# A change to a kernel

A Trainium2 kernel in raw Bass. Each change is traced through the code before it is run; then its result is given, and at the end why.

## The inputs

From the reference program:

~~~python
kernel_name = 'mk_hybrid_d1_jaxref_r8_5f1b7d'
~~~

The reference program's inputs, by name, type and shape:

~~~text
L0_attn_a_x: float32 [8, 512, 128]
L0_attn_a_w_qkv: float32 [128, 384]
L0_attn_a_b_qkv: float32 [384]
L0_attn_a_w_out: float32 [128, 128]
L0_attn_a_b_out: float32 [128]
L0_attn_a_ln_g: float32 [128]
L0_attn_a_ln_b: float32 [128]
L0_attn_b_Wq: float32 [128, 128]
L0_attn_b_Wk: float32 [128, 128]
L0_attn_b_Wv: float32 [128, 128]
L0_attn_b_Wo: float32 [128, 128]
L0_ffn_Wr: float32 [8, 128]
L0_ffn_br: float32 [8]
L0_ffn_W1: float32 [8, 512, 128]
L0_ffn_b1: float32 [8, 512]
L0_ffn_W2: float32 [8, 128, 512]
L0_ffn_b2: float32 [8, 128]
L0_ffn_ln_w: float32 [128]
L0_ffn_ln_b: float32 [128]
~~~

## The kernel

This version passes the check below. Parts that the changes do not touch are left out, as marked.

~~~python
from contextlib import ExitStack
import concourse.bass as bass
import concourse.mybir as mybir
from concourse.alu_op_type import AluOpType as ALU
F32 = mybir.dt.float32
F32R = mybir.dt.float32r
BF16 = mybir.dt.bfloat16
U32 = mybir.dt.uint32
ACT = mybir.ActivationFunctionType
AX = mybir.AxisListType
P = 128
B, L, D = 8, 512, 128
T = L // P
NH, HD = 16, 8
HS = 32
NG = NH // 4
E, F = 8, 512
FT = F // P
J = E * FT
RG = 3
RP = 5
PW = 1280
LAG = 6
NEG = -3.0e38
SCALE = float(HD) ** -0.5
K_OFF = [0, 512, 1024, 896]
K_BANK = [(3, 0), (4, 0), (5, 0), (4, 384)]
Q_BANK = [(1, 384), (2, 0), (1, 0), (0, 0)]
BY_ACT = {1: [0], 2: [0, 2, 5, 6]}
BY_DVE = {1: [1, 2, 3, 4, 5, 6, 7], 2: [1, 3, 4, 7]}
PER = {}
def at(name, n, k):
    return PER[name] * n + k
def mix_done(r, e):
    for name, experts in (("act", BY_ACT[r]), ("dve", BY_DVE[r])):
        if e in experts:
            return f"r{r}_mix_{name}", experts.index(e) + 1
def build(nc, x, out, w):
    ctx = ExitStack()
    with ctx:
        def sb(name, shape, dt=F32):
            return ctx.enter_context(nc.sbuf_tensor(name, shape, dt))
        S = {}
        def sem(name, per):
            S[name] = ctx.enter_context(nc.semaphore(name))
            PER[name] = per
        def wait(eng, name, n, k):
            v = at(name, n, k)
            if not isinstance(v, int) or v > 0:
                eng.wait_ge(S[name], v)
        def settle(eng):
            eng.nop(nofuse=True)
        ident = sb("ident", [P, P])
        head_mask = sb("head_mask", [P, P])
        causal = sb("causal", [P, L])
        ident_b = sb("ident_b", [P, P], BF16)
        later = sb("later", [P, P], BF16)
        expert_id = sb("expert_id", [P, T, 2, E])
        minus_half = sb("minus_half", [P, T])
        base_e = sb("base_e", [P, T])
        low_rows = sb("low_rows", [P, 2])
        max_rows = sb("max_rows", [P, 2])
        pick = sb("pick", [2 * E, E, P], F32R)
        w1h, w1l = sb("w1h", [P, J * P], F32R), sb("w1l", [P, J * P], F32R)
        w2h, w2l = sb("w2h", [P, J * P], F32R), sb("w2l", [P, J * P], F32R)
        b1 = sb("b1", [P, J])
        b2 = sb("b2", [2 * E, D])
        wsh, wsl = sb("wsh", [P, 2, NG * P], F32R), sb("wsl", [P, 2, NG * P], F32R)
        wvh, wvl = sb("wvh", [P, D], F32R), sb("wvl", [P, D], F32R)
        wo = sb("wo", [P, D])
        wqkv = sb("wqkv", [P, 3 * D])
        wout = sb("wout", [P, D])
        wr_parts = sb("wr_parts", [P, 2, E], F32R)
        bkv = sb("bkv", [P, 2 * D])
        bout = sb("bout", [P, D])
# ... lines 76 to 79 left out
        x1, x2, x3 = sb("x1", [P, T, D]), sb("x2", [P, T, D]), sb("x3", [P, T, D])
# ... lines 81 to 86 left out
        kv = sb("kv", [P, T, 2 * D])
        sm = sb("sm", [P, P])
        smx = sb("smx", [P, 4])
        cwT = [sb("cwT0", [2 * E, L], F32R), sb("cwT1", [2 * E, L], F32R)]
        mix = sb("mix", [P, E, L])
        acc = sb("acc", [P, L])
        work = sb("work", [P, RP * PW])
        g32 = [work[:, k * L:(k + 1) * L] for k in range(RG)]
        weighted = [work[:, (RG + k) * L:(RG + k + 1) * L] for k in range(2)]
        parts = sb("parts", [P, 10 * L], F32R)
        gh = [parts[:, k * L:(k + 1) * L] for k in range(RG)]
        gl = [parts[:, (RG + k) * L:(RG + k + 1) * L] for k in range(RG)]
        stack = [[parts[:, (2 * g + s) * L:(2 * g + s + 1) * L] for s in range(2)] for g in range(NG)]
        stack_low = [parts[:, (8 + s) * L:(9 + s) * L] for s in range(2)]
        V = sb("V", [P, T, NH, HS])
        hmax = sb("hmax", [P, NG, 4, T])
        spread = sb("spread", [P, T, P])
        junk = sb("junk", [P, 2, L], BF16)
        oT = sb("oT", [P, L])
        inv = sb("inv", [P, T, 4])
        o = sb("o", [P, T, D])
        LNS = ["la", "lb", "l1", "l2", "l3", "z1", "z2"]
        ln = {k: (sb(f"{k}_st", [P, T, 6]), sb(f"{k}_mv", [P, T, 2]), sb(f"{k}_ve", [P, T]), sb(f"{k}_rs", [P, T]))
              for k in LNS}
# ... lines 111 to 115 left out
        share = sb("share", [P, T, 2])
        chosen = sb("chosen", [P, T, 2, E])
        cw = sb("cw", [P, T, E])
        cwp = sb("cwp", [P, T, 2 * E])
        bank = [ctx.enter_context(nc.psum_tensor(f"bank{k}", [P, L], F32)) for k in range(8)]
        PV, MISC = bank[6], bank[7]
        LOADS = ["w1", "w2", "b1", "b2a", "b2b", "wk", "wq", "wv", "wo", "wqkv", "wout", "wr", "bkv", "bout",
                 "lnw", "br", "g", "b", "bq"]
        for k in LOADS:
            sem("ld_" + k, 16)
        sem("x_loaded", 16)
        sem("z_stored", 16)
        sem("pool_const", 1)
# ... lines 129 to 142 left out
        sem("summed", E - 1)
# ... lines 144 to 171 left out
        sem("ktv_exp", 1)
        sem("ktv_soft", 2)
        sem("lin_mixed", 1)
        sem("lin_copied", 1)
        sem("lin_out", 1)
        sem("x1_done", 1)
        sem("stack_mm", 2 * NG)
        sem("stack_low", 2 * NG)
        sem("stack_done", 2 * NG)
        sem("v_mm", 1)
        sem("v_done", 1)
        sem("logit_mm", 3 * NH)
        sem("max_done", 4 * NH)
# ... lines 185 to 187 left out
        sem("pair_mm", 3 * NH)
        sem("exp_done", 3 * NH)
# ... lines 190 to 200 left out
        def every_iteration(eng, body):
            body(0, False, True)
            with eng.Fori(1, B - 1) as i:
                body(i, True, True)
            body(B - 1, True, False)
            body(B, True, False)
        made = {}
        W_PARTS = []
        for src, hi, lo in ((mix[:, :, :].rearrange("p e n -> p (e n)"), w1h, w1l), (work[:, 0:J * P], w2h, w2l)):
            for k in range(4):
                c = slice(k * J * P // 4, (k + 1) * J * P // 4)
                W_PARTS.append((src[:, c], hi[:, c], lo[:, c]))
        block = ctx.enter_context(nc.Block())
        @block.sync
        def _(sp):
            def load(name, dst, src):
                sp.dma_start(dst, src).then_inc(S["ld_" + name], 16)
            sp.dma_start(x0[:, :, :], x_tiles[0]).then_inc(S["x_loaded"], 16)
            load("wqkv", wqkv[:, :], w["wqkv"])
            load("g", cols[:, 0:1], w["g"])
            load("b", cols[:, 1:2], w["b"])
            load("bq", cols[:, 2:3], w["bqkv"][0:D].rearrange("(p a) -> p a", a=1))
            load("bkv", bkv[:, :], w["bqkv"][D:3 * D].partition_broadcast(P))
            load("bout", bout[:, :], w["bout"].partition_broadcast(P))
            load("wout", wout[:, :], w["wout"])
            load("wr", lg[:, 0, :], w["wr"])
            load("br", br[:, :], w["br"].partition_broadcast(P))
            sp.dma_start(lnb[:, :], w["lnb"].partition_broadcast(P)).then_inc(S["z_stored"], 16)
            load("w1", mix[:, :, :], w["w1"].rearrange("p (e n) -> p e n", e=E))
            load("w2", work[:, 0:J * P], w["w2"])
            load("b1", b1[:, :], w["b1"])
            load("b2a", b2[0:E, :], w["b2"])
            load("b2b", b2[E:2 * E, :], w["b2"])
            load("wk", x2[:, 0, :], w["wk"])
            load("wq", x2[:, 1, :], w["wq"])
            load("wv", x2[:, 2, :], w["wv"])
            load("wo", wo[:, :], w["wo"])
            load("lnw", lnw[:, :], w["lnw"].partition_broadcast(P))
            def body(i, second, more):
                if more:
                    wait(sp, "x1_done", i, 1)
                    sp.dma_start(x0[:, :, :], x_tiles[i + 1]).then_inc(S["x_loaded"], 16)
                if second:
                    wait(sp, "z2_affine", i - 1, 2)
                    sp.dma_start(out_tiles[i - 1], z[:, :, :]).then_inc(S["z_stored"], 16)
            every_iteration(sp, body)
            wait(sp, "z_stored", B, 16)
        @block.gpsimd
        def _(gp):
            consts = [0]
            def const(ins):
                ins.then_inc(S["pool_const"], 1)
                consts[0] += 1
                gp.wait_ge(S["pool_const"], consts[0])
            def keep(ap, op, fill, base, pattern, mult):
                const(nc.gpsimd.affine_select(out=ap, in_=ap, compare_op=op, fill=fill, base=base,
                                              pattern=pattern, channel_multiplier=mult))
            def rstd(k, n, eps):
                st, mv, ve, rs = ln[k]
                wait(gp, k + "_moments", n, T)
                settle(gp)
                nc.gpsimd.tensor_scalar(ve[:, :], mv[:, :, 1], eps, None, ALU.add).then_inc(S[k + "_vareps"], 1)
                wait(gp, k + "_vareps", n, 1)
                nc.gpsimd.tensor_tensor(rs[:, :], ve[:, :], minus_half[:, :], ALU.pow).then_inc(S[k + "_rstd"], 1)
            def router(r, n):
                wait(gp, f"r{r}_pick", n, 11)
                nc.gpsimd.tensor_tensor(ratio[:, :], base_e[:, :], gap[:, :], ALU.pow).then_inc(S[f"r{r}_ratio"], 1)
            def moe_sum(n, e):
                wait(gp, "weighted_done", n, e + 1)
                if e > 1:
                    wait(gp, "summed", n, e - 1)
                nc.gpsimd.tensor_tensor(acc[:, :], acc[:, :], weighted[e % 2], ALU.add).then_inc(S["summed"], 1)
            def bias_x(s, xt, n):
                k = ("l1", "l3")[s]
                wait(gp, k + "_normed", n, T)
                nc.gpsimd.tensor_tensor(xt[:, :, :], xt[:, :, :], lnb[:, None, :].to_broadcast([P, T, D]),
                                        ALU.add).then_inc(S[f"x{2 * s + 1}_biased"], 1)
            def affine(s, n, xin, dst):
                wait(gp, f"z{s}_normed", n, T)
                nc.gpsimd.tensor_tensor(z[:, :, :], z[:, :, :], lnw[:, None, :].to_broadcast([P, T, D]),
                                        ALU.mult).then_inc(S[f"z{s}_affine"], 1)
                wait(gp, f"z{s}_affine", n, 1)
                wait(gp, f"x{2 * s - 1}_biased", n, 1)
                nc.gpsimd.tensor_tensor(dst[:, :, :], z[:, :, :], xin[:, :, :], ALU.add).then_inc(S[f"z{s}_affine"], 1)
            def x0_plus_xa(n):
                wait(gp, "la_normed", n, T)
                nc.gpsimd.tensor_tensor(x0[:, :, :], x0[:, :, :], xa[:, :, :], ALU.add).then_inc(S["x0_sums"], 1)
            def x0_plus_bias(n):
                wait(gp, "x0_sums", n, 1)
                nc.gpsimd.tensor_tensor(x0[:, :, :], x0[:, :, :], bout[:, None, :].to_broadcast([P, T, D]),
                                        ALU.add).then_inc(S["x0_sums"], 1)
            const(nc.gpsimd.memset(minus_half[:, :], -0.5))
            const(nc.gpsimd.memset(base_e[:, :], 2.718281828459045))
# ... lines 294 to 296 left out
            rstd("la", 0, 1e-5)
            gp.wait_ge(S["ld_bout"], 16)
            x0_plus_xa(0)
            rstd("lb", 0, 1e-5)
# ... lines 301 to 313 left out
                                 allow_small_or_imprecise_dtypes=True))
            made["expert_id"] = consts[0]
            rstd("l1", 0, 1e-5)
            wait(gp, "z_stored", 0, 16)
            bias_x(0, x1, 0)
            router(1, 0)
            const(nc.gpsimd.memset(causal[:, :], 0.0))
            keep(causal[:, L - P:L], ALU.is_ge, NEG, 0, [[-1, P]], 1)
            const(nc.gpsimd.memset(ident_b[:, :], 0.0))
            keep(ident_b[:, :], ALU.not_equal, 1.0, 0, [[-1, P]], 1)
            const(nc.gpsimd.memset(later[:, :], 0.0))
            keep(later[:, :], ALU.is_ge, NEG, 0, [[1, P]], -1)
            const(nc.gpsimd.memset(h[1][:, :, :], 0.0))
            for k, (lo, hi) in enumerate(((HD, 2 * HD), (2 * HD, 3 * HD), (3 * HD, 3 * HD + 2))):
                const(nc.gpsimd.memset(h[1][:, k, :].rearrange("p (j r) -> p j r", r=HS)[:, :, lo:hi], 1.0))
            const(nc.gpsimd.memset(V[:, :, :, :], 0.0))
            const(nc.gpsimd.memset(V[:, :, :, HD:HD + 1], 1.0))
            const(nc.gpsimd.memset(spread[:, :, :], 0.0))
            made["all"] = consts[0]
            gp.wait_ge(S["ld_lnw"], 16)
            def body(i, second, more):
                last = isinstance(i, int) and i == B
                if last:
                    rstd("l3", i - 1, 1e-5)
                    bias_x(1, x3, i - 1)
                    router(2, i - 1)
                else:
                    for e in range(1, E):
                        if second:
                            if e == 2:
                                rstd("l3", i - 1, 1e-5)
                            if e == 3:
                                bias_x(1, x3, i - 1)
                            if e == 5:
                                router(2, i - 1)
                            if e == 6 and more:
                                rstd("la", i + 1, 1e-5)
                            if e == 7 and more:
                                x0_plus_xa(i + 1)
                        elif e == 1:
                            rstd("la", i + 1, 1e-5)
                            x0_plus_xa(i + 1)
                            rstd("lb", i + 1, 1e-5)
                            x0_plus_bias(i + 1)
                        moe_sum(2 * i - 1 if second else 0, e)
                if second:
                    for e in range(1, E):
                        if not last:
                            if e == 1:
                                if more:
                                    rstd("lb", i + 1, 1e-5)
                                    x0_plus_bias(i + 1)
                                rstd("z1", i, 1e-12)
                                affine(1, i, x1, x2)
                                rstd("l2", i, 1e-5)
                        moe_sum(2 * i - 1 if last else 2 * i, e)
                else:
                    rstd("z1", i, 1e-12)
                    affine(1, i, x1, x2)
                    rstd("l2", i, 1e-5)
                if more:
                    rstd("l1", i + 1, 1e-5)
                    bias_x(0, x1, i + 1)
                if second:
                    rstd("z2", i - 1, 1e-12)
                    affine(2, i - 1, x3, z)
                if more:
                    router(1, i + 1)
            every_iteration(gp, body)
        @block.scalar
        def _(ac):
            def act(out_, in_, fn, name, **kw):
                return nc.scalar.activation(out_, in_, fn, **kw).then_inc(S[name], 1)
            def high_part(t, slot, n):
                wait(ac, f"t{t}_turned", n, 1)
                act(hh[slot][:, :], MISC[:, :], ACT.Copy, f"t{t}_high")
            def router(r, n):
                wait(ac, f"r{r}_turned", n, 1)
                act(cwT[r - 1][:, :], MISC[0:2 * E, :], ACT.Copy, f"r{r}_cwT")
            def mix_copy(r, n, e, src, nmoe=None):
                assert mix_done(r, e)[0] == f"r{r}_mix_act"
                wait(ac, f"r{r}_spread", n, e + 1)
                if nmoe is not None:
                    wait(ac, "weighted_done", nmoe, e + 1)
                act(mix[:, e, :], src[:, :], ACT.Copy, f"r{r}_mix_act")
            def moe_gelu(n, j):
                wait(ac, "up_done", n, j + 1)
                wait(ac, "split_done", n, j - RG + 1)
                nc.scalar.activation(g32[j % RG], bank[j % 4][:, :], ACT.Gelu, bias=b1[:, j:j + 1])
                wait(ac, "down_done", n, j - RG + 1)
                act(gh[j % RG], bank[j % 4][:, :], ACT.Gelu, "gelu_done", bias=b1[:, j:j + 1])
            def moe(n, beside):
                for j in range(J):
                    moe_gelu(n, j)
                    beside(j)
            def linear_1a(n, src):
                wait(ac, "xn_turned", n, 1)
                act(xnT[:, :], src[:, :], ACT.Identity, "xn_ready", scale=cols[:, 0:1], bias=cols[:, 1:2])
            def linear_1b(n, src):
                wait(ac, "q_done", n, 1)
                act(qT[:, :], src[:, :], ACT.Identity, "q_biased", bias=cols[:, 2:3])
            def linear_2a(n):
                wait(ac, "ktv_max", n, 2)
                act(sm[:, :], sm[:, :], ACT.Exp, "ktv_exp", bias=smx[:, 0:1], accum_out=smx[:, 1:2])
            def linear_2b(n):
                wait(ac, "lin_mixed", n, 1)
                act(xnT[:, :], MISC[:, :], ACT.Copy, "lin_copied")
            def pv_copy(i, g):
                wait(ac, "pv_done", i, g + 1)
                wait(ac, "pv_turned", i, g)
                act(oT[:, :], PV[:, :], ACT.Copy, "pv_copied")
            def o_copy(i):
                wait(ac, "o_turned", i, 1)
                act(oT[:, :], MISC[:, :], ACT.Copy, "o_copied")
            for k in ("g", "b", "bq"):
                ac.wait_ge(S["ld_" + k], 16)
            def weight_high(k):
                if k == 0:
                    ac.wait_ge(S["ld_w1"], 16)
                if k == 4:
                    ac.wait_ge(S["ld_w2"], 16)
                src, hi, _ = W_PARTS[k]
                act(hi, src, ACT.Copy, "w_high")
            linear_1a(0, PV)
            weight_high(0)
            weight_high(1)
            linear_1b(0, PV)
            weight_high(2)
# ... lines 442 to 449 left out
            router(1, 0)
            ac.wait_ge(S["w_low"], 4)
            mix_copy(1, 0, 0, MISC)
            ac.wait_ge(S["ld_b1"], 16)
            ac.wait_ge(S["w_low"], 8)
            def body(i, second, more):
                last = isinstance(i, int) and i == B
# ... lines 457 to 495 left out
                    if last:
                        return
                else:
                    high_part(2, 0, i)
                if more:
                    linear_2a(i + 1)
                for u in range(2 * NG):
                    g, s = u // 2, u % 2
                    wait(ac, "stack_mm", i, u + 1)
                    wait(ac, "stack_done", i, u - 1)
                    act(stack_low[u % 2], bank[u % 6][:, :], ACT.Copy, "stack_low", scale=low_rows[:, s:s + 1])
                wait(ac, "v_mm", i, 1)
                act(V[:, :, :, 0:HD], MISC[:, :].rearrange("p (t h d) -> p t h d", t=T, d=HD), ACT.Copy, "v_done")
                for s in range(NH + LAG):
                    if s >= LAG:
                        hd = s - LAG
                        if hd >= RP:
                            wait(ac, "pv_done", i, (hd - RP) // 4 + 1)
                        pr = work[:, (hd % RP) * PW:(hd % RP + 1) * PW]
                        for u, (lo, hi) in enumerate(((0, 512), (512, 1024), (1024, 1280))):
                            wait(ac, "pair_mm", i, 3 * hd + u + 1)
                            act(pr[:, lo:hi], bank[3 + u][:, 0:hi - lo], ACT.Exp, "exp_done", scale=SCALE)
                    if more:
                        if s == 1:
                            linear_2b(i + 1)
                        if s == 6:
                            high_part(1, 0, i + 1)
                        if s == 15:
# ... lines 524 to 532 left out
        def _(ve):
            def stats(k, src, n, ready=None):
                st, mv, _, _ = ln[k]
                for t in range(T):
# ... lines 537 to 543 left out
            def norm(k, dst, src, n):
                st, mv, _, rs = ln[k]
                wait(ve, k + "_rstd", n, 1)
                for t in range(T):
                    nc.vector.tensor_scalar(dst[:, t, :], src[:, t, :], mv[:, t, 0:1], rs[:, t:t + 1],
                                            ALU.subtract, ALU.mult).then_inc(S[k + "_normed"], 1)
            consts = [0]
            def const(ins):
                ins.then_inc(S["dve_const"], 1)
                consts[0] += 1
            def settled():
                ve.wait_ge(S["dve_const"], consts[0])
            def split(hi, lo, src):
                const(nc.vector.tensor_copy(hi, src))
                settled()
                const(nc.vector.tensor_tensor(lo, src, hi.bitcast(F32), ALU.subtract))
            def weight_low(k):
                src, hi, lo = W_PARTS[k]
                ve.wait_ge(S["w_high"], k + 1)
                nc.vector.tensor_tensor(lo, src, hi.bitcast(F32), ALU.subtract).then_inc(S["w_low"], 1)
            def low_part(t, slot, n):
                wait(ve, f"t{t}_high", n, 1)
                nc.vector.tensor_tensor(hl[slot][:, :], MISC[:, :], hh[slot][:, :].bitcast(F32),
                                        ALU.subtract).then_inc(S[f"t{t}_low"], 1)
            def router_1(r, n):
# ... lines 569 to 571 left out
                nc.vector.tensor_tensor(lg[:, :, :], both[:, :, 0, :], br[:, None, :].to_broadcast([P, T, E]),
                                        ALU.add).then_inc(S[k], 1)
                wait(ve, k, n, 1)
                nc.vector.tensor_tensor(lg[:, :, :], lg[:, :, :], both[:, :, 1, :], ALU.add).then_inc(S[k], 1)
# ... lines 576 to 606 left out
            def moe_split(n, j):
                wait(ve, "gelu_done", n, j + 1)
                wait(ve, "down_done", n, j - RG + 1)
                nc.vector.tensor_tensor(gl[j % RG], g32[j % RG], gh[j % RG].bitcast(F32),
                                        ALU.subtract).then_inc(S["split_done"], 1)
            def mix_copy(r, n, e, src, nmoe=None):
                assert mix_done(r, e)[0] == f"r{r}_mix_dve"
                wait(ve, f"r{r}_spread", n, e + 1)
                if nmoe is not None:
                    wait(ve, "weighted_done", nmoe, e + 1)
                nc.vector.tensor_copy(mix[:, e, :], src[:, :]).then_inc(S[f"r{r}_mix_dve"], 1)
# ... lines 618 to 634 left out
            def end_moe(s, n, z_free):
                wait(ve, f"z{s}_back", n, 1)
                wait(ve, *z_free)
                nc.vector.tensor_tensor(z[:, :, :], MISC[:, :].rearrange("p (t d) -> p t d", t=T), h[s - 1][:, :, :],
                                        ALU.add).then_inc(S[f"z{s}_resid"], 1)
            def z_stats(s, n):
                wait(ve, f"z{s}_resid", n, 1)
                stats(f"z{s}", z, n)
            def linear_a(n):
                wait(ve, "x_loaded", n, 16)
                stats("la", x0, n)
            def linear_b(n):
                stats("lb", xa, n, lambda t: wait(ve, "la_normed", n, t + 1))
            def linear_kv(n, c, src):
                wait(ve, "kv_done", n, c + 1)
                nc.vector.tensor_tensor(kv[:, 2 * c:2 * c + 2, :], src[:, :].rearrange("p (t d) -> p t d", t=2),
                                        bkv[:, None, :].to_broadcast([P, 2, 2 * D]), ALU.add).then_inc(S["kv_biased"], 1)
            def linear_max(n, src):
                wait(ve, "ktv_done", n, 1)
                nc.vector.tensor_tensor(sm[:, :], src[:, 0:P], head_mask[:, :], ALU.add).then_inc(S["ktv_max"], 1)
                wait(ve, "ktv_max", n, 1)
                nc.vector.tensor_reduce(smx[:, 0:1], sm[:, :], AX.X, ALU.max, negate=True).then_inc(S["ktv_max"], 1)
            def linear_2a(n):
                wait(ve, "ktv_exp", n, 1)
                nc.vector.reciprocal(smx[:, 2:3], smx[:, 1:2]).then_inc(S["ktv_soft"], 1)
                wait(ve, "ktv_soft", n, 1)
                nc.vector.tensor_scalar(sm[:, :], sm[:, :], smx[:, 2:3], None, ALU.mult).then_inc(S["ktv_soft"], 1)
            def linear_2b(n):
                wait(ve, "lin_out", n, 1)
                wait(ve, "x0_sums", n, 2)
                nc.vector.tensor_tensor(x1[:, :, :], MISC[:, :].rearrange("p (t d) -> p t d", t=T), x0[:, :, :],
                                        ALU.add).then_inc(S["x1_done"], 1)
# ... lines 667 to 722 left out
            def body(i, second, more):
                last = isinstance(i, int) and i == B
                def beside_1(j):
# ... lines 726 to 751 left out
                            settled()
                            made["stacks"] = consts[0]
                        return
                    if j == 3:
                        normalize(i - 1, NG - 1)
                    if j == 11:
                        x3_sum(i - 1, ("r1_ratio", i, 1))
                    if j == 13:
                        norm("l3", h[1], x3, i - 1)
                    if j == 18:
                        low_part(3, 1, i - 1)
                    if j == 22:
                        router_1(2, i - 1)
# ... lines 765 to 824 left out
                    end_moe(2, i - 1, ("z_stored", i - 1, 16))
                    z_stats(2, i - 1)
                    norm("z2", z, z, i - 1)
                    return
                if more:
                    linear_2a(i + 1)
                for u in range(2 * NG):
                    g, s = u // 2, u % 2
                    wait(ve, "stack_low", i, u + 1)
                    nc.vector.scalar_tensor_tensor(
                        out=stack[g][s], in0=bank[u % 6][:, :], scalar=max_rows[:, s:s + 1],
                        in1=stack_low[u % 2].bitcast(F32), op0=ALU.add, op1=ALU.subtract,
                    ).then_inc(S["stack_done"], 1)
                for s in range(NH + LAG):
                    if s < NH:
                        g, j = s // 4, s % 4
                        for k, qt in enumerate((3, 2, 0, 1)):
                            b_, c = Q_BANK[qt]
                            n_ = (qt + 1) * P
                            wait(ve, "logit_mm", i, 3 * s + b_ + 1)
                            wait(ve, "max_done", i, 4 * s + k - 1)
                            settle(ve)
                            nc.vector.tensor_tensor_reduce(
                                junk[:, k % 2, 0:n_], bank[b_][:, c:c + n_], causal[:, L - n_:L], 1.0, NEG,
                                ALU.add, ALU.max, hmax[:, g, j, qt:qt + 1]).then_inc(S["max_done"], 1)
                        if j == 3:
                            src = hmax[:, g, :, :].rearrange("p j t -> p t j")
                            dst = spread[:, :, :].rearrange("p t (j r) -> p t j r", r=HS)
                            wait(ve, "max_done", i, 4 * s + 4)
                            wait(ve, "max_turned", i, g)
                            nc.vector.tensor_copy(dst[:, :, :, 3 * HD].bitcast(F32R), src).then_inc(S["max_spread"], 1)
                            wait(ve, "max_spread", i, 2 * g + 1)
                            nc.vector.tensor_tensor(dst[:, :, :, 3 * HD + 1], src, dst[:, :, :, 3 * HD],
                                                    ALU.subtract).then_inc(S["max_spread"], 1)
                    if s in (5, 9, 13, 17):
                        g = (s - 5) // 4
                        wait(ve, "max_turned", i, g + 1)
                        nc.vector.tensor_tensor(stack[g][1], stack[g][1].bitcast(F32), MISC[:, :],
                                                ALU.subtract).then_inc(S["max_in_q"], 1)
                    if second:
                        if s == 0:
                            end_moe(2, i - 1, ("z1_affine", i, 2))
                        if s == 6:
                            z_stats(2, i - 1)
# ... lines 869 to 886 left out
                    if s in (12, 16, 20):
                        normalize(i, (s - 12) // 4)
            def x3_sum(i, x3_free):
                wait(ve, "wo_done", i, 1)
                wait(ve, *x3_free)
                nc.vector.tensor_tensor(x3[:, :, :], MISC[:, :].rearrange("p (t d) -> p t d", t=T), x2[:, :, :],
                                        ALU.add).then_inc(S["x3_done"], 1)
                wait(ve, "x3_done", i, 1)
                stats("l3", x3, i)
            def normalize(i, g):
                wait(ve, "pv_turned", i, g + 1)
                wait(ve, "o_normed", i, g)
                src = MISC[:, :].rearrange("p (t j r) -> p t j r", t=T, r=HS)
                nc.vector.reciprocal(inv[:, :, :], src[:, :, :, HD]).then_inc(S["inv_done"], 1)
                wait(ve, "inv_done", i, g + 1)
                nc.vector.tensor_tensor(
                    o[:, :, :].rearrange("p t (g j d) -> p t g j d", g=NG, d=HD)[:, :, g], src[:, :, :, 0:HD],
                    inv[:, :, :, None].to_broadcast([P, T, 4, HD]), ALU.mult).then_inc(S["o_normed"], 1)
            every_iteration(ve, body)
        @block.tensor
        def _(pe):
            BANKS = {"MISC": MISC, "PV": PV}
            read_by = {}
            def misc_free(reader, which="MISC"):
                if which in read_by:
                    wait(pe, *read_by[which])
                read_by[which] = reader
            def turn(src, ready, name, n, reader, which="MISC"):
                misc_free(reader, which)
                for t in range(T):
                    ready(t)
                    ins = nc.tensor.transpose(BANKS[which][:, t * P:(t + 1) * P], src[:, t, :], ident[:, :])
                ins.then_inc(S[name], 1)
            def three(dst, ah, al, bh, bl, start=True, stop=True):
                nc.tensor.matmul(dst, ah, bh, start=start, stop=False)
                nc.tensor.matmul(dst, al, bh, start=False, stop=False)
                return nc.tensor.matmul(dst, ah, bl, start=False, stop=stop)
            def moe_up(n, j, slot):
                c = slice(j * P, (j + 1) * P)
                wait(pe, "gelu_done", n, j - 3)
                three(bank[j % 4][:, :], w1h[:, c], w1l[:, c], hh[slot][:, :], hl[slot][:, :]).then_inc(S["up_done"], 1)
# ... lines 928 to 972 left out
            def linear_1a(n, which):
                turn(nrm, lambda t: wait(pe, "lb_normed", n, t + 1), "xn_turned", n, ("xn_ready", n, 1), which)
# ... lines 975 to 982 left out
            def linear_q(n, which):
                misc_free(("q_biased", n, 1), which)
                wait(pe, "xn_ready", n, 1)
                nc.tensor.matmul(BANKS[which][:, :], wqkv[:, 0:D], xnT[:, :], start=True, stop=True
                                 ).then_inc(S["q_done"], 1)
# ... lines 988 to 994 left out
            def linear_2a(n):
                misc_free(("lin_copied", n, 1))
                wait(pe, "ktv_soft", n, 2)
                nc.tensor.matmul(MISC[:, :], sm[:, :], qT[:, :], start=True, stop=True).then_inc(S["lin_mixed"], 1)
            def linear_2b(n):
                misc_free(("x1_done", n, 1))
                for t in range(T):
                    c = slice(t * P, (t + 1) * P)
                    ins = nc.tensor.matmul(MISC[:, c], xnT[:, c], wout[:, :], start=True, stop=True)
                ins.then_inc(S["lin_out"], 1)
# ... lines 1005 to 1023 left out
            def body(i, second, more):
# ... lines 1025 to 1029 left out
                def turn_3():
                    turn(h[1], lambda t: wait(pe, "l3_normed", n, t + 1), "t3_turned", n, ("t3_low", n, 1))
                def turn_2():
                    turn(nrm, lambda t: wait(pe, "l2_normed", i, t + 1), "t2_turned", i, ("t2_low", i, 1))
# ... lines 1034 to 1083 left out
                if second:
                    wait(pe, "max_done", n, 4 * NH)
                if not last:
                    moe(2 * i - 1 if second else 0, 0, beside_1,
# ... lines 1088 to 1102 left out
                    turn_2()
                if last:
                    moe_back(2, n, 2 * i - 1)
                    return
                nmoe = 2 * i if second else 0
                wait(pe, "gelu_done", nmoe, J)
                for u in range(2 * NG):
                    g, s = u // 2, u % 2
                    c = slice(g * P, (g + 1) * P)
                    wait(pe, "stack_done", i, u - 5)
                    if u == 4:
                        wait(pe, "weighted_done", nmoe, E)
                    if u == 0:
                        wait(pe, "t2_low", i, 1)
# ... lines 1117 to 1120 left out
                misc_free(("v_done", i, 1))
                for t in range(T):
                    c = slice(t * P, (t + 1) * P)
                    ins = three(MISC[:, c], hh[0][:, c], hl[0][:, c], wvh[:, :], wvl[:, :])
                ins.then_inc(S["v_mm"], 1)
                for s in range(NH + LAG):
                    if s == 0:
                        wait(pe, "stack_done", i, 2 * NG)
                    if s in (5, 9, 13, 17):
                        g = (s - 5) // 4
                        turn(spread, lambda t: wait(pe, "max_spread", i, 2 * g + 2) if t == 0 else None,
                             "max_turned", i, ("max_in_q", i, g + 1))
                    for u in range(3):
                        if s < NH:
                            g, rows = s // 4, slice((s % 4) * HS, (s % 4 + 1) * HS)
                            wait(pe, "max_done", i, 4 * (s - 1) + (1, 3, 4)[u])
                            for qt in ((3,), (2, 0), (1,))[u]:
                                c0 = Q_BANK[qt][1]
                                ins = nc.tensor.matmul(
                                    bank[u][:, c0:c0 + (qt + 1) * P], stack[g][1][rows, qt * P:(qt + 1) * P],
                                    stack[g][0][rows, 0:(qt + 1) * P], start=True, stop=True)
                            ins.then_inc(S["logit_mm"], 1)
                        if s >= LAG:
                            hd = s - LAG
                            g, rows = hd // 4, slice((hd % 4) * HS, (hd % 4 + 1) * HS)
                            wait(pe, "max_in_q", i, g + 1)
                            wait(pe, "exp_done", i, 3 * (hd - 1) + u + 1)
                            for kt in ((0,), (1, 3), (2,))[u]:
                                b_, c0 = K_BANK[kt]
                                nc.tensor.matmul(
                                    bank[b_][:, c0:c0 + L - kt * P], stack[g][0][rows, kt * P:(kt + 1) * P],
                                    stack[g][1][rows, kt * P:L], start=True, stop=False)
                                ins = nc.tensor.matmul(bank[b_][:, c0:c0 + P], ident_b[:, :], later[:, :],
                                                       start=False, stop=True)
                            ins.then_inc(S["pair_mm"], 1)
                    if second and s == 0:
                        moe_back(2, i - 1, 2 * i)
                    if more:
# ... lines 1159 to 1177 left out
            def o_turn(i):
                turn(o, lambda t: wait(pe, "o_normed", i, NG) if t == 0 else None, "o_turned", i, ("o_copied", i, 1))
            def out_proj(i):
                misc_free(("x3_done", i, 1))
                wait(pe, "o_copied", i, 1)
                for t in range(T):
                    c = slice(t * P, (t + 1) * P)
                    ins = nc.tensor.matmul(MISC[:, c], oT[:, c], wo[:, :], start=True, stop=True)
                ins.then_inc(S["wo_done"], 1)
            def values(i, g):
                wait(pe, "v_done", i, 1)
                misc_free(("pv_copied", i, g + 1), "PV")
                wait(pe, "exp_done", i, 3 * (4 * g + 4))
                for kt in range(T):
                    for j in range(4):
                        hd = 4 * g + j
                        a = (hd % RP) * PW + K_OFF[kt]
                        ins = nc.tensor.matmul(PV[j * HS:(j + 1) * HS, kt * P:L], V[:, kt, hd, :],
                                               work[:, a:a + L - kt * P], start=kt == 0, stop=kt == T - 1,
                                               skip_group_check=True)
                ins.then_inc(S["pv_done"], 1)
            def values_back(i, g):
                misc_free(("o_normed", i, g + 1))
                wait(pe, "pv_copied", i, g + 1)
                for t in range(T):
                    ins = nc.tensor.transpose(MISC[:, t * P:(t + 1) * P], oT[:, t * P:(t + 1) * P], ident[:, :])
                ins.then_inc(S["pv_turned"], 1)
            every_iteration(pe, body)
def kernel(**a):
# ... lines 1207 to 1209 left out
    def f(name):
        return np.asarray(a[name])
    def c(v):
        return np.ascontiguousarray(v)
    w1, w2 = f("L0_ffn_W1"), f("L0_ffn_W2")
# ... lines 1215 to 1236 left out
    w = {k: nc.dram_tensor(f"in_{k}", v.shape, mybir.dt.from_np(v.dtype), kind="ExternalInput").ap()
         for k, v in laid.items()}
    out = nc.dram_tensor("out", (B, L, D), F32, kind="ExternalOutput").ap()
# ... lines 1240 to 1243 left out
~~~

## The check

Each version is built for the chip and then run in the instruction-level simulator with its race detector on. The run must end, and the outputs must be finite and agree with the reference within bounds. A version can fail by a data race, a semaphore race, a deadlock, NaN or inf, wrong values, a read of memory that it has not written, or a refusal by the build. The simulator fills memory that was never written with NaN and refuses most reads of bytes that still belong to an earlier tile.

## Change 1, to the kernel above

~~~diff
--- before.py
+++ after.py
@@ -19,6 +19,7 @@
 J = E * FT
 RG = 3
 RP = 5
+STACKS = [(0, 0), (0, 1), (1, 0), (1, 1), (2, 1), (3, 1), (2, 0), (3, 0)]
 PW = 1280
 LAG = 6
 NEG = -3.0e38
@@ -52,7 +53,6 @@
             eng.nop(nofuse=True)
         ident = sb("ident", [P, P])
         head_mask = sb("head_mask", [P, P])
-        causal = sb("causal", [P, L])
         ident_b = sb("ident_b", [P, P], BF16)
         later = sb("later", [P, P], BF16)
         expert_id = sb("expert_id", [P, T, 2, E])
@@ -90,18 +90,25 @@
         cwT = [sb("cwT0", [2 * E, L], F32R), sb("cwT1", [2 * E, L], F32R)]
         mix = sb("mix", [P, E, L])
         acc = sb("acc", [P, L])
-        work = sb("work", [P, RP * PW])
+        work = sb("work", [P, 3 * PW])
         g32 = [work[:, k * L:(k + 1) * L] for k in range(RG)]
         weighted = [work[:, (RG + k) * L:(RG + k + 1) * L] for k in range(2)]
-        parts = sb("parts", [P, 10 * L], F32R)
+        parts = sb("parts", [P, 2 * RG * L], F32R)
         gh = [parts[:, k * L:(k + 1) * L] for k in range(RG)]
         gl = [parts[:, (RG + k) * L:(RG + k + 1) * L] for k in range(RG)]
-        stack = [[parts[:, (2 * g + s) * L:(2 * g + s + 1) * L] for s in range(2)] for g in range(NG)]
-        stack_low = [parts[:, (8 + s) * L:(9 + s) * L] for s in range(2)]
+        q_stack = [parts[:, g * L:(g + 1) * L] for g in range(NG)]
+        stack_low = [parts[:, (NG + k) * L:(NG + k + 1) * L] for k in range(2)]
+        k_stack = sb("k_stack", [P, 2, L], F32R)
+        k_alone = [sb(f"k_alone{b}", [P, L], F32R) for b in range(8)]
+        mix_flat = mix[:, :, :].rearrange("p e n -> p (e n)")
+        def probs(hd, lo, hi):
+            k = hd % RP
+            if k < 3:
+                return work[:, k * PW + lo:k * PW + hi]
+            return mix_flat[:, 2 * L + (k - 3) * PW + lo:2 * L + (k - 3) * PW + hi]
         V = sb("V", [P, T, NH, HS])
         hmax = sb("hmax", [P, NG, 4, T])
         spread = sb("spread", [P, T, P])
-        junk = sb("junk", [P, 2, L], BF16)
         oT = sb("oT", [P, L])
         inv = sb("inv", [P, T, 4])
         o = sb("o", [P, T, D])
@@ -119,7 +126,7 @@
         cwp = sb("cwp", [P, T, 2 * E])
         bank = [ctx.enter_context(nc.psum_tensor(f"bank{k}", [P, L], F32)) for k in range(8)]
         PV, MISC = bank[6], bank[7]
-        LOADS = ["w1", "w2", "b1", "b2a", "b2b", "wk", "wq", "wv", "wo", "wqkv", "wout", "wr", "bkv", "bout",
+        LOADS = ["w1", "w2", "w2b", "b1", "b2a", "b2b", "wk", "wq", "wv", "wo", "wqkv", "wout", "wr", "bkv", "bout",
                  "lnw", "br", "g", "b", "bq"]
         for k in LOADS:
             sem("ld_" + k, 16)
@@ -175,6 +182,7 @@
         sem("lin_copied", 1)
         sem("lin_out", 1)
         sem("x1_done", 1)
+        sem("k_placed", NH)
         sem("stack_mm", 2 * NG)
         sem("stack_low", 2 * NG)
         sem("stack_done", 2 * NG)
@@ -206,10 +214,13 @@
             body(B, True, False)
         made = {}
         W_PARTS = []
-        for src, hi, lo in ((mix[:, :, :].rearrange("p e n -> p (e n)"), w1h, w1l), (work[:, 0:J * P], w2h, w2l)):
-            for k in range(4):
-                c = slice(k * J * P // 4, (k + 1) * J * P // 4)
-                W_PARTS.append((src[:, c], hi[:, c], lo[:, c]))
+        for k in range(4):
+            c = slice(k * J * P // 4, (k + 1) * J * P // 4)
+            W_PARTS.append((mix_flat[:, c], w1h[:, c], w1l[:, c]))
+        w2_place = ((work[:, 0:1024], 0), (work[:, 1024:2048], 1024), (work[:, 2048:3584], 2048), (acc[:, :], 3584))
+        for src, a in w2_place:
+            c = slice(a, a + src.shape[-1])
+            W_PARTS.append((src, w2h[:, c], w2l[:, c]))
         block = ctx.enter_context(nc.Block())
         @block.sync
         def _(sp):
@@ -227,7 +238,8 @@
             load("br", br[:, :], w["br"].partition_broadcast(P))
             sp.dma_start(lnb[:, :], w["lnb"].partition_broadcast(P)).then_inc(S["z_stored"], 16)
             load("w1", mix[:, :, :], w["w1"].rearrange("p (e n) -> p e n", e=E))
-            load("w2", work[:, 0:J * P], w["w2"])
+            load("w2", work[:, 0:J * P - L], w["w2"][:, 0:J * P - L])
+            load("w2b", acc[:, :], w["w2"][:, J * P - L:J * P])
             load("b1", b1[:, :], w["b1"])
             load("b2a", b2[0:E, :], w["b2"])
             load("b2b", b2[E:2 * E, :], w["b2"])
@@ -282,6 +294,14 @@
                 wait(gp, f"z{s}_affine", n, 1)
                 wait(gp, f"x{2 * s - 1}_biased", n, 1)
                 nc.gpsimd.tensor_tensor(dst[:, :, :], z[:, :, :], xin[:, :, :], ALU.add).then_inc(S[f"z{s}_affine"], 1)
+            def place_k(i, hd):
+                g, rows = hd // 4, slice((hd % 4) * HS, (hd % 4 + 1) * HS)
+                wait(gp, "stack_done", i, STACKS.index((g, 0)) + 1)
+                if hd >= 8:
+                    wait(gp, "pair_mm", i, 3 * (hd - 7))
+                settle(gp)
+                nc.gpsimd.tensor_copy(k_alone[hd % 8][rows, :], k_stack[rows, g % 2, :].bitcast(F32)
+                                      ).then_inc(S["k_placed"], 1)
             def x0_plus_xa(n):
                 wait(gp, "la_normed", n, T)
                 nc.gpsimd.tensor_tensor(x0[:, :, :], x0[:, :, :], xa[:, :, :], ALU.add).then_inc(S["x0_sums"], 1)
@@ -317,8 +337,6 @@
             wait(gp, "z_stored", 0, 16)
             bias_x(0, x1, 0)
             router(1, 0)
-            const(nc.gpsimd.memset(causal[:, :], 0.0))
-            keep(causal[:, L - P:L], ALU.is_ge, NEG, 0, [[-1, P]], 1)
             const(nc.gpsimd.memset(ident_b[:, :], 0.0))
             keep(ident_b[:, :], ALU.not_equal, 1.0, 0, [[-1, P]], 1)
             const(nc.gpsimd.memset(later[:, :], 0.0))
@@ -327,6 +345,8 @@
             for k, (lo, hi) in enumerate(((HD, 2 * HD), (2 * HD, 3 * HD), (3 * HD, 3 * HD + 2))):
                 const(nc.gpsimd.memset(h[1][:, k, :].rearrange("p (j r) -> p j r", r=HS)[:, :, lo:hi], 1.0))
             const(nc.gpsimd.memset(V[:, :, :, :], 0.0))
+            for b in range(8):
+                const(nc.gpsimd.tensor_copy(k_alone[b][:, :], V[:, 0, :, :].rearrange("p h r -> p (h r)")))
             const(nc.gpsimd.memset(V[:, :, :, HD:HD + 1], 1.0))
             const(nc.gpsimd.memset(spread[:, :, :], 0.0))
             made["all"] = consts[0]
@@ -371,14 +391,26 @@
                     rstd("z1", i, 1e-12)
                     affine(1, i, x1, x2)
                     rstd("l2", i, 1e-5)
+                if last:
+                    rstd("z2", i - 1, 1e-12)
+                    affine(2, i - 1, x3, z)
+                    return
+                for hd in range(8):
+                    place_k(i, hd)
                 if more:
                     rstd("l1", i + 1, 1e-5)
                     bias_x(0, x1, i + 1)
+                place_k(i, 8)
                 if second:
                     rstd("z2", i - 1, 1e-12)
-                    affine(2, i - 1, x3, z)
+                for hd in range(9, 12):
+                    place_k(i, hd)
                 if more:
                     router(1, i + 1)
+                for hd in range(12, 16):
+                    place_k(i, hd)
+                if second:
+                    affine(2, i - 1, x3, z)
             every_iteration(gp, body)
         @block.scalar
         def _(ac):
@@ -432,6 +464,7 @@
                     ac.wait_ge(S["ld_w1"], 16)
                 if k == 4:
                     ac.wait_ge(S["ld_w2"], 16)
+                    ac.wait_ge(S["ld_w2b"], 16)
                 src, hi, _ = W_PARTS[k]
                 act(hi, src, ACT.Copy, "w_high")
             linear_1a(0, PV)
@@ -499,8 +532,7 @@
                     high_part(2, 0, i)
                 if more:
                     linear_2a(i + 1)
-                for u in range(2 * NG):
-                    g, s = u // 2, u % 2
+                for u, (g, s) in enumerate(STACKS):
                     wait(ac, "stack_mm", i, u + 1)
                     wait(ac, "stack_done", i, u - 1)
                     act(stack_low[u % 2], bank[u % 6][:, :], ACT.Copy, "stack_low", scale=low_rows[:, s:s + 1])
@@ -511,10 +543,9 @@
                         hd = s - LAG
                         if hd >= RP:
                             wait(ac, "pv_done", i, (hd - RP) // 4 + 1)
-                        pr = work[:, (hd % RP) * PW:(hd % RP + 1) * PW]
                         for u, (lo, hi) in enumerate(((0, 512), (512, 1024), (1024, 1280))):
                             wait(ac, "pair_mm", i, 3 * hd + u + 1)
-                            act(pr[:, lo:hi], bank[3 + u][:, 0:hi - lo], ACT.Exp, "exp_done", scale=SCALE)
+                            act(probs(hd, lo, hi), bank[3 + u][:, 0:hi - lo], ACT.Exp, "exp_done", scale=SCALE)
                     if more:
                         if s == 1:
                             linear_2b(i + 1)
@@ -755,7 +786,7 @@
                     if j == 3:
                         normalize(i - 1, NG - 1)
                     if j == 11:
-                        x3_sum(i - 1, ("r1_ratio", i, 1))
+                        x3_sum(i - 1, ("summed", 2 * i - 1, 1))
                     if j == 13:
                         norm("l3", h[1], x3, i - 1)
                     if j == 18:
@@ -828,11 +859,12 @@
                     return
                 if more:
                     linear_2a(i + 1)
-                for u in range(2 * NG):
-                    g, s = u // 2, u % 2
+                for u, (g, s) in enumerate(STACKS):
                     wait(ve, "stack_low", i, u + 1)
+                    if s == 0:
+                        wait(ve, "k_placed", i, 4 * (g - 1))
                     nc.vector.scalar_tensor_tensor(
-                        out=stack[g][s], in0=bank[u % 6][:, :], scalar=max_rows[:, s:s + 1],
+                        out=(k_stack[:, g % 2, :], q_stack[g])[s], in0=bank[u % 6][:, :], scalar=max_rows[:, s:s + 1],
                         in1=stack_low[u % 2].bitcast(F32), op0=ALU.add, op1=ALU.subtract,
                     ).then_inc(S["stack_done"], 1)
                 for s in range(NH + LAG):
@@ -842,11 +874,8 @@
                             b_, c = Q_BANK[qt]
                             n_ = (qt + 1) * P
                             wait(ve, "logit_mm", i, 3 * s + b_ + 1)
-                            wait(ve, "max_done", i, 4 * s + k - 1)
-                            settle(ve)
-                            nc.vector.tensor_tensor_reduce(
-                                junk[:, k % 2, 0:n_], bank[b_][:, c:c + n_], causal[:, L - n_:L], 1.0, NEG,
-                                ALU.add, ALU.max, hmax[:, g, j, qt:qt + 1]).then_inc(S["max_done"], 1)
+                            nc.vector.tensor_reduce(hmax[:, g, j, qt:qt + 1], bank[b_][:, c:c + n_], AX.X,
+                                                    ALU.max).then_inc(S["max_done"], 1)
                         if j == 3:
                             src = hmax[:, g, :, :].rearrange("p j t -> p t j")
                             dst = spread[:, :, :].rearrange("p t (j r) -> p t j r", r=HS)
@@ -859,7 +888,7 @@
                     if s in (5, 9, 13, 17):
                         g = (s - 5) // 4
                         wait(ve, "max_turned", i, g + 1)
-                        nc.vector.tensor_tensor(stack[g][1], stack[g][1].bitcast(F32), MISC[:, :],
+                        nc.vector.tensor_tensor(q_stack[g], q_stack[g].bitcast(F32), MISC[:, :],
                                                 ALU.subtract).then_inc(S["max_in_q"], 1)
                     if second:
                         if s == 0:
@@ -1106,8 +1135,7 @@
                     return
                 nmoe = 2 * i if second else 0
                 wait(pe, "gelu_done", nmoe, J)
-                for u in range(2 * NG):
-                    g, s = u // 2, u % 2
+                for u, (g, s) in enumerate(STACKS):
                     c = slice(g * P, (g + 1) * P)
                     wait(pe, "stack_done", i, u - 5)
                     if u == 4:
@@ -1124,6 +1152,8 @@
                     ins = three(MISC[:, c], hh[0][:, c], hl[0][:, c], wvh[:, :], wvl[:, :])
                 ins.then_inc(S["v_mm"], 1)
                 for s in range(NH + LAG):
+                    if s < NH and s % 4 == 0:
+                        wait(pe, "stack_done", i, max(u for u, (g, _) in enumerate(STACKS) if g == s // 4) + 1)
                     if s == 0:
                         wait(pe, "stack_done", i, 2 * NG)
                     if s in (5, 9, 13, 17):
@@ -1132,24 +1162,28 @@
                              "max_turned", i, ("max_in_q", i, g + 1))
                     for u in range(3):
                         if s < NH:
-                            g, rows = s // 4, slice((s % 4) * HS, (s % 4 + 1) * HS)
+                            g = s // 4
+                            if u == 0:
+                                wait(pe, "k_placed", i, s + 1)
                             wait(pe, "max_done", i, 4 * (s - 1) + (1, 3, 4)[u])
                             for qt in ((3,), (2, 0), (1,))[u]:
                                 c0 = Q_BANK[qt][1]
-                                ins = nc.tensor.matmul(
-                                    bank[u][:, c0:c0 + (qt + 1) * P], stack[g][1][rows, qt * P:(qt + 1) * P],
-                                    stack[g][0][rows, 0:(qt + 1) * P], start=True, stop=True)
+                                nc.tensor.matmul(
+                                    bank[u][:, c0:c0 + (qt + 1) * P], q_stack[g][:, qt * P:(qt + 1) * P],
+                                    k_alone[s % 8][:, 0:(qt + 1) * P], start=True, stop=False)
+                                ins = nc.tensor.matmul(bank[u][:, c0 + qt * P:c0 + (qt + 1) * P], later[:, :],
+                                                       ident_b[:, :], start=False, stop=True)
                             ins.then_inc(S["logit_mm"], 1)
                         if s >= LAG:
                             hd = s - LAG
-                            g, rows = hd // 4, slice((hd % 4) * HS, (hd % 4 + 1) * HS)
+                            g = hd // 4
                             wait(pe, "max_in_q", i, g + 1)
                             wait(pe, "exp_done", i, 3 * (hd - 1) + u + 1)
                             for kt in ((0,), (1, 3), (2,))[u]:
                                 b_, c0 = K_BANK[kt]
                                 nc.tensor.matmul(
-                                    bank[b_][:, c0:c0 + L - kt * P], stack[g][0][rows, kt * P:(kt + 1) * P],
-                                    stack[g][1][rows, kt * P:L], start=True, stop=False)
+                                    bank[b_][:, c0:c0 + L - kt * P], k_alone[hd % 8][:, kt * P:(kt + 1) * P],
+                                    q_stack[g][:, kt * P:L], start=True, stop=False)
                                 ins = nc.tensor.matmul(bank[b_][:, c0:c0 + P], ident_b[:, :], later[:, :],
                                                        start=False, stop=True)
                             ins.then_inc(S["pair_mm"], 1)
@@ -1191,9 +1225,9 @@
                 for kt in range(T):
                     for j in range(4):
                         hd = 4 * g + j
-                        a = (hd % RP) * PW + K_OFF[kt]
+                        a = K_OFF[kt]
                         ins = nc.tensor.matmul(PV[j * HS:(j + 1) * HS, kt * P:L], V[:, kt, hd, :],
-                                               work[:, a:a + L - kt * P], start=kt == 0, stop=kt == T - 1,
+                                               probs(hd, a, a + L - kt * P), start=kt == 0, stop=kt == T - 1,
                                                skip_group_check=True)
                 ins.then_inc(S["pv_done"], 1)
             def values_back(i, g):
~~~

### Trace

1. Hunks in order.
- `STACKS` sets a new order for the eight stack products.
- `causal` goes.
- `work` shrinks to 3·PW, `parts` to 6·L. New: `q_stack` (parts 0–3), `k_stack`, eight `k_alone`, and `probs` (work, or `mix` slices 2–6); `stack_low` moves to parts 4–5. `junk` goes.
- New semaphores `ld_w2b` and `k_placed` (16 per iteration).
- `W_PARTS`: the w2 tail is staged in `acc`, with a split load.
- GpSimd `place_k` copies 32 rows of `k_stack` into `k_alone[hd % 8]`.
- GpSimd: causal setup goes, `k_alone` is zeroed from `V`, and the body tail is reordered with `affine(2, ...)` last.
- ScalarE: `ld_w2b` wait, `STACKS` loop, exp into `probs`.
- VectorE: `x3_sum` waits on `summed`, the stack loop gains a `k_placed` wait, and `tensor_reduce` replaces the masked reduce.
- TensorE: `STACKS` loop, new waits, 128-row matmuls plus a mask matmul on banks 0–2, `values` reads `probs`.

2. SBUF per partition. Freed: `causal` 2048, `junk` 2048, `work` 2·5120 = 10240, `parts` 4·2048 = 8192, in all 22528 bytes. Added: `k_stack` 4096 and `k_alone` 16384, in all 20480. The kernel shrinks by 2048 bytes.

3. Extents. `g32` and `weighted` end at column 2560 and the w2 load at 3584, both inside 3840. `probs` for k = 3, 4 covers `mix_flat` 1024..3584 of 4096. `w2_place` covers 0..4096 without gaps. The `acc` part is read by `weight_low(7)`; ScalarE waits `ac.wait_ge(S["w_low"], 8)` before its first Gelu. The first write of `acc` after the load is in moe_weigh, left out.

4. Who writes `k_alone` first? The copy from `V[:, 0]` follows `const(memset(V, 0.0))`, which waits on `pool_const`, and each copy waits on its own count before the ones are set. All eight tiles are zero. Heads hd and hd+8 share `hd % 4`, so only one row block of each tile is ever non-zero. Both operands are SBUF, legal for GpSimd. A 128-row contraction against the zero rows gives the per-head product, and `q_stack` is fully written by the stack loop.

5. Reuse of `k_stack`. u = 6 is (2,0), slot 0: VectorE waits `k_placed >= 4`, heads 0–3 copied. u = 7 is (3,0), slot 1: it waits for 8. For g = 0 and 1 in iteration 1 the values are 16−4 = 12 and 16. Heads 0–7 need only `stack_done` 1 and 3, and `place_k` 0–7 comes first in the GpSimd tail, so `stack_done` reaches 8. Slot 0 in the next iteration needs heads 8–11 copied, which the count 12 gives.

6. Reuse of `k_alone`. `place_k(hd)` for hd ≥ 8 waits `pair_mm >= 3*(hd-7)`: for hd = 8 that is 3, all pairs of head 0, issued at s = 6. TensorE needs `k_placed >= 9` at s = 8. For hd = 15 the wait is 24, head 7 at s = 13, needed at s = 15. Matmuls complete in program order, as the Trainium skill, "TensorE: Matmul & The Clock Gate", states, so the logit reads are finished too. Across iterations, `stack_done` follows `stack_mm`, which follows the earlier pair matmuls.

7. GpSimd tail against TensorE. `place_k(8)` sits behind `rstd("l1", i + 1)`, and ScalarE's `high_part(1, 0, i + 1)` at s = 6 shows l1 is due before s = 8. `place_k(9)` sits behind `rstd("z2")`, whose stats VectorE issues at s = 6. `place_k(12)` sits behind `router(1, i + 1)`, which needs `r1_pick` 11; where VectorE issues those picks is in lines left out.

8. `affine(2, i - 1, x3, z)` now runs after `place_k(i, 15)`. It reads `x3`, and `x3_sum(i, ...)` in the next body overwrites `x3` after `summed >= 7*(2i+1)+1`. That count comes from the first `moe_sum` of the next GpSimd body, issued after the affine. The Trainium skill, "GPSIMD Engine Reference", has each core work in strict order on its own 16 partitions, so completion of the later add implies every core finished the affine read. The last trip's `x3_sum` is in lines left out.

9. Mask matmul. `later[p, f]` is NEG where f < p. `later.T @ ident_b` gives out[q, k] = `later[k, q]`, NEG where k > q, which is the causal mask. On bank 1 the qt = 2 group closes before the qt = 0 group starts, and columns 384..512 are disjoint from 0..384. Adding a logit to −3e38 stays finite. The dropped `max_done` wait guarded `junk`, which is gone; `hmax` elements are distinct.

10. Moved `stack_low` now aliases `gl[1]`, `gl[2]`; before it aliased nothing. `moe_down` reads them on TensorE before the stack matmuls, and ScalarE waits `stack_mm` u+1, so the write follows those reads. `q_stack[3]` is `gl[0]`, reached through `stack_low` the same way.

11. Does `probs` in `mix` collide with the mixes? Heads with hd % 5 = 3, 4 are 3, 4, 8, 9, 13, 14, covering slices 2–6. Exp writes follow `pair_mm`, after `wait(pe, "weighted_done", nmoe, E)` at u = 4, so the old mix reads are done. The mix copied in printed setup form is `mix_copy(1, 0, 0, MISC)`, slice 0, outside the range; the in-loop copies are left out. The last reads are `values(i, 3)` on heads 13, 14. A later `mix_copy` waits on `r1_spread`, a TensorE count, and that closes it if the spread is issued after `values(i, 3)`. That placement is in lines left out.

12. Slot reuse of `probs`. `wait(ac, "pv_done", i, (hd - RP) // 4 + 1)` keeps five slots: head 5 waits group 0, head 15 waits group 2, which holds head 10. Unchanged arithmetic over new addresses, and `values` reads them with the same map.

13. GpSimd writes into an F32R tile. `place_k` reads an F32 view and writes `float32r`; VectorE's `split` writes the same dtype. For a GpSimd compute copy into `float32r` the Trainium skill does not say. The values copied are already rounded.

14. Weighing. No printed line gives a certain fault. The open points rest on left-out lines: a cycle through `router(1, i + 1)` before `place_k(12)`, a mix copy into slices 2–6 during attention, and the last trip's `x3` guard. The riskiest printed access is the overwrite of `k_alone[hd % 8]` under TensorE reads, closed by `wait(gp, "pair_mm", i, 3 * (hd - 7))`. The forecast is a pass, with a deadlock or a data race next.

Verdict before the run: it passes the check (chance of passing: 57 in 100).

### Result

The version failed with a data race.

~~~text
RaceCondition: Serialization hazard (Pool instruction with Q7 core 2 reading SBUF partitions 32-47 then Pool instruction with Q7 core 0 reading SBUF partitions 32-47): the earlier instruction is Pool instruction #78 and engine Pool is only synchronized with Pool instructions through #77 when the current instruction issues; two Q7 cores both reading, or both writing, the same 16 SBUF partitions at the same time can corrupt data and hang the Pool engine (seen on trn2 hardware). Make the Pool engine wait for the earlier instruction's completion before it issues the current one.
Earlier instruction:
I-299 :  PL TensorTensor wait:S[l1_normed]>=8 out=[dt.float32@x1_set:[[512, 128], [1, 512]]] in=[dt.float32@x1_set:[[512, 128], [1, 512]], dt.float32@lnb_set:[[128, 128], [0, 4], [1, 128]]] op=AluOpType.add  update:S[x1_biased]++1
Current instruction:
I-307 :  PL TensorCopy out=[dt.float32r@k_alone1_set+16384:[[512, 32], [1, 512]]] in=[dt.float32@k_stack_set+32768:[[1024, 32], [1, 512]]]  update:S[k_placed]++1
~~~

## Trying a fix

The message pairs `bias_x(0, x1, 1)`, whose `l1_normed` wait of 8 is 4·1+4, with `place_k(0, 9)`, whose rows are 32 to 63. Cores count from the operand's start partition: core 2 reads partitions 32-47 for the add, core 0 for the copy. `stack_done` and `pair_mm` say nothing of the add; Pool is ordered only through #77. Change 1's partial-row `tensor_copy` set this off. This repair supplies completion waits on both sides of the copies. Into them: the last `moe_sum`, `bias_x`, `rstd("z2")` and `router(1, i + 1)`, each unwaited by Pool. Out of them: the next full-height instruction, so `place_k` waits for its own `k_placed`. Copies among themselves keep one core per partition. Full-height alternatives would undo the row placement.

~~~diff
--- before.py
+++ after.py
@@ -303,4 +303,5 @@
                 nc.gpsimd.tensor_copy(k_alone[hd % 8][rows, :], k_stack[rows, g % 2, :].bitcast(F32)
                                       ).then_inc(S["k_placed"], 1)
+                wait(gp, "k_placed", i, hd + 1)
             def x0_plus_xa(n):
                 wait(gp, "la_normed", n, T)
@@ -396,4 +397,5 @@
                     affine(2, i - 1, x3, z)
                     return
+                wait(gp, "summed", 2 * i, E - 1)
                 for hd in range(8):
                     place_k(i, hd)
@@ -401,11 +403,14 @@
                     rstd("l1", i + 1, 1e-5)
                     bias_x(0, x1, i + 1)
+                    wait(gp, "x1_biased", i + 1, 1)
                 place_k(i, 8)
                 if second:
                     rstd("z2", i - 1, 1e-12)
+                    wait(gp, "z2_rstd", i - 1, 1)
                 for hd in range(9, 12):
                     place_k(i, hd)
                 if more:
                     router(1, i + 1)
+                    wait(gp, "r1_ratio", i + 1, 1)
                 for hd in range(12, 16):
                     place_k(i, hd)
~~~

Each new wait counts increments of Pool instructions already issued, so none can add a cycle, and no space is used. Every switch between full-height work and a copy at partitions 32, 64 or 96 then has a completed predecessor. The counts, such as 7·2i+7 for `summed`, match each semaphore's increments per round. What remains is what the first fault hid: the left-out `r1_pick` and mix placements could still give a deadlock or race. A pass is more likely than not. Chance of passing: 66 in 100.

The patched version passed the check.

The run confirms that the added waits clear the reported clash and that nothing behind it fails the check; the patched version was not run on a chip. The patch cures the fault, with somewhat more order than needed: `place_k` also waits between copies that keep the same core on each partition. No hunk was tested alone. The `sem` lines for `x1_biased`, `z2_rstd` and `r1_ratio` are left out, so of the waited counts only those of `summed` and `k_placed` can be recounted in full from the printed code. "Full-height alternatives would undo the row placement" is too broad: `k_alone` could hold the same values.

## Why change 1 failed

The message gives the rule: two Q7 cores must not both read, or both write, the same 16 partitions at once. No tensor need be shared. Before the change, the printed GpSimd neighbours of `bias_x` all spanned 128 partitions, so each partition kept its core.

The message says that such an overlap can corrupt data and hang the Pool engine, as seen on trn2 hardware; harm from this kernel on a chip is not shown here.

The trace in hindsight. No step compared the sliced copy with its neighbours on GpSimd. Step 4 closed the new operands with "Both operands are SBUF, legal for GpSimd", and steps 5 and 6 followed only shared bytes. The core mapping cited in step 8, "its own 16 partitions", was never questioned for `k_alone[hd % 8][rows, :]`, which starts at partition 32, 64 or 96 unless `hd % 4` is 0. As a fixed map it is false there.

Step 7 visited the place but asked only about deadlock, and it is false on the first trip. "`place_k(9)` sits behind `rstd("z2")`" holds only under `if second:`. With i = 0 only `place_k(i, 8)` stands between `bias_x` and `place_k(i, 9)`, and nothing between those two makes Pool wait on `x1_biased`. That order is printed, as is the slice, so step 14's "No printed line gives a certain fault" is false too, and with it the forecast of a pass.

The byte sums of step 2 and the counts of steps 5 and 6 recount correctly. Of the points left open in step 14, `probs` in `mix` and the `x3` guard stand unchanged in the patched version. `router(1, i + 1)` keeps its place and gains a wait on `r1_ratio` behind it. The run met no fault at any of the three.

To carry over. When a change adds or moves a GpSimd instruction whose operands start at another partition than those of its neighbours, list the GpSimd instructions before and after it on each trip, the first included.
